# A change to a kernel

A Trainium2 kernel in raw Bass. Each change is traced through the code before it is run; then its result is given, and at the end why.

## The inputs

From the reference program:

~~~python
kernel_name = 'mk_audio_tower_d2_tok_audfeat256_r4_0c0dd4'
~~~

The reference program's inputs, by name, type and shape:

~~~text
x: float32 [64, 375, 16]
L0_tok_W: float32 [64, 256]
L0_tok_b: float32 [64]
L0_tok_gamma: float32 [64]
L0_tok_beta: float32 [64]
L0_attn_Wq: float32 [64, 64]
L0_attn_Wk: float32 [32, 64]
L0_attn_Wv: float32 [32, 64]
L0_attn_Wo: float32 [64, 64]
L0_ffn_gate_w: float32 [64, 8]
L0_ffn_gate_b: float32 [8]
L0_ffn_W1: float32 [8, 64, 128]
L0_ffn_b1: float32 [8, 128]
L0_ffn_W2: float32 [8, 128, 64]
L0_ffn_b2: float32 [8, 64]
L1_attn_x_mix: float32 [6, 64]
L1_attn_W_r: float32 [64, 64]
L1_attn_W_k: float32 [64, 64]
L1_attn_W_v: float32 [64, 64]
L1_attn_W_o: float32 [64, 64]
L1_attn_A_w: float32 [64, 64]
L1_attn_B_w: float32 [64, 64]
L1_attn_b_w: float32 [64]
L1_attn_A_a: float32 [64, 64]
L1_attn_B_a: float32 [64, 64]
L1_attn_b_a: float32 [64]
L1_attn_A_g: float32 [64, 128]
L1_attn_B_g: float32 [128, 64]
L1_attn_k_k: float32 [64]
L1_attn_k_a: float32 [64]
L1_attn_r_k: float32 [64]
L1_attn_gn_w: float32 [64]
L1_attn_gn_b: float32 [64]
L1_ffn_route_id: int32 [64]
L1_ffn_Wi: float32 [128, 64]
L1_ffn_bi: float32 [128]
L1_ffn_Wr: float32 [2, 16, 128, 128]
L1_ffn_br: float32 [2, 16, 128]
L1_ffn_Ws: float32 [2, 1, 128, 128]
L1_ffn_bs: float32 [2, 1, 128]
L1_ffn_Wo: float32 [64, 128]
L1_ffn_bo: float32 [64]
~~~

## The kernel

This version passes the check below. Parts that the changes do not touch are left out, as marked.

~~~python
import numpy as np
import concourse.bass as bass
from concourse import mybir
from contextlib import ExitStack
B, S_IN, F_IN = 64, 375, 16
PATCH, STRIDE, D = 16, 8, 64
T = (S_IN - PATCH) // STRIDE + 1
NH, NKV, HD = 8, 4, 8
E, HID = 8, 128
NR = 16
NL = 2
C = 4
PP = B // 2 // C
W = PP * T
LEVELS = (2, 4, 8, 16)
GT = 120
GROUPS_OF_TOKENS = W // GT
RT = 2 * GROUPS_OF_TOKENS
DECAY = -0.6065306597126334
SS_SCALE = 2.0 ** 20
NEG = -1.0e30
GROUPS = [
    [("tokA", 64), ("tokB", 64), ("mean", 128), ("cent", 128), ("vecs", 36)],
    [("wq", 128), ("wqr", 128), ("wk", 128), ("wkr", 128), ("wv", 2 * NKV * HD), ("cosq", T), ("sinq", T),
     ("cosk", T), ("sink", T), ("headmask", NH), ("identf", 128), ("wo", 128)],
    [("gw", 2 * E), ("gb", E), ("desc", E), ("b1", E), ("w1", E * HID), ("w2", E * D), ("b2", 128)],
    [("Wr", 128), ("Wk", 128), ("Wvf", 128), ("Aw", 128), ("Bw", 128), ("Aa", 128), ("Ba", 128),
# ... lines 28 to 31 left out
COL, GROUP_OF, N_CONST = {}, {}, 0
GROUP_RANGE = []
for _g, _names in enumerate(GROUPS):
    _start = N_CONST
    for _n, _w in _names:
        COL[_n] = (N_CONST, _w)
        GROUP_OF[_n] = _g
        N_CONST += _w
    GROUP_RANGE.append((_start, N_CONST))
VECS = ["tok_b", "gamma", "beta", "b_w", "b_a", "k_k", "k_a", "r_k", "gn_w", "gn_b", "bi", "bo",
        "eps_ln", "eps_gn", "zero", "ten_ln2", "mix0", "mix1", "mix2", "mix3", "mix4", "mix5", "eidx", "shared",
        "cw_mid", "cw_low", "rb_mid", "rb_low", "feat0", "feat1", "tok0", "tok1", "tok", "early0", "early1"]
H_, N_ = 0, W
def slot(i):
    return i * W
Q_, KX_, VD_ = 5 * W, 8 * W, 16 * W
PB_ = VD_ + PP * 2 * NKV * 18
PT_ = PB_ + 512
XT_ = PT_ + 512
CH = T + 1
PH, HW = PP // 2, W // 2
CW_PARTS = ((0, 0, GT), (2, 0, GT), (1, 0, HW - GT), (1, HW - GT, GT))
HG = NH // 2
PT_COL, PV_COL = HG * T, HG * T + 256
M4_, L_, TT_, U_, Y_ = slot(11), slot(9), slot(3), slot(19), slot(3)
KR_ = slot(1)
X_, VT_, LT_, TB_, SA_ = ((slot(5), slot(7)), (slot(1), slot(17)), (slot(10), slot(15)),
                               (slot(5), slot(7)), (slot(5), slot(19)))
WG1_ = slot(19) + PP * D
ARENA = WG1_ + 2 * PP * 128
CW_ = slot(13) + 160
G_ = (slot(6), slot(17))
SEMS = """rb_steps r_steps g_steps cst0 cst1 cst2 cst3 cst4 cst_bf ids psum0 init oneka rb_split
r_id r_oh wsI wsum
tok_mm tok_y h0 ln_xc ln_sq ln_var ln_log ln_rs ln_out
q_mm q_mul q_sum k_mm k_mul k_sum kx v_mm vd s_mm s_max s_sub s_exp pt_mm pt_ev pv_mm o_rec att
attT_mm attT wo_mm h1
gate_mm g_sub g_exp cw cwT_mm c_hi c_r c_mid cwT b2_mm b2_add
# ... lines 70 to 74 left out
LNS = ["lt", "l1", "l2", "l3", "gn", "l4"]
SEMS += [f"x{c}" for c in range(C)] + [f"wg{l}_{c}" for l in range(NL) for c in range(C)]
LAG = 2
def schedule():
    order = []
    def stage(*steps):
        for name, i in steps:
            order.extend((name, i, c) for c in range(C))
    def norm(k):
        stage(("mean", k), ("var", k))
    stage(("tok", 0))
    norm(0)
    norm(1)
    stage(("q", 0), ("k", 0), ("v", 0), ("s", 0), ("e", 0))
    units = [(i, c) for i in range(PP) for c in range(C)]
    for n in range(len(units) + LAG):
        if n < len(units):
            i, c = units[n]
            order.append(("t", i, c))
        if 1 <= n <= len(units):
            i, c = units[n - 1]
            order.append(("pv", i, c))
            if i < PP - 1:
                order.append(("s", i + 1, c))
        if n >= LAG:
            i, c = units[n - LAG]
            if i < PP - 1:
                order.append(("e", i + 1, c))
    stage(("attT", 0), ("wo", 0))
    norm(2)
    stage(("gate", 0))
    order.append(("top2", 0, 0))
    stage(("hid", 0), ("hid", 1), ("cwT", 0), ("cw2", 0), ("b2", 0), ("cb", 0), ("y", 0))
    for i in range(1, E):
        stage(("cb", i))
        if i + 1 < E:
            stage(("hid", i + 1))
        stage(("y", i))
    norm(3)
# ... lines 114 to 128 left out
ORDER = schedule()
COUNT = {}
for _name, _i, _c in ORDER:
    COUNT[_name, _i, _c] = 1 + sum(1 for key in COUNT if key[0] == _name)
def audio_tower(nc, xT, consts, masks_bf, route, wr, out):
    fp32, bf16, i32 = mybir.dt.float32, mybir.dt.bfloat16, mybir.dt.int32
    ALU, ACT, AX = mybir.AluOpType, mybir.ActivationFunctionType, mybir.AxisListType
    ctx = ExitStack()
    with ctx:
        def sb(name, shape, dt):
            return ctx.enter_context(nc.sbuf_tensor(name, shape, dt))
        sem = {n: ctx.enter_context(nc.semaphore(n)) for n in SEMS}
        K = sb("K", [128, N_CONST], fp32)
        KB = sb("KB", [128, 128 + T + E * 128], bf16)
        arena = sb("arena", [128, C, ARENA], fp32)
        WG0 = sb("WG0", [128, B, 128], fp32)
        rid = sb("rid", [1, B], i32)
        ride = sb("ride", [1, B], i32)
        ridb = sb("ridb", [3 * (NR + 1), B], i32)
        oneh = sb("oneh", [3 * (NR + 1), B], bf16)
        rb_split = sb("rb_split", [3 * (NR + 1), 2, NL * 128], bf16)
        smax = sb("smax", [128, C, NH], fp32)
        orec = sb("orec", [128, C, NH], fp32)
        oneka = sb("oneka", [128, 1], fp32)
        PS = ctx.enter_context(nc.psum_tensor("PS", [128, 2 * C, 512], fp32))
        def k(name, lo=0, hi=None, p0=0, p1=128):
            o, w = COL[name]
            return K[p0:p1, o + lo:o + (w if hi is None else hi)]
        def vec(name):
            o = COL["vecs"][0] + VECS.index(name)
            return K[:, o:o + 1]
        def a(c, off, n=W, p0=0, p1=128):
            return arena[p0:p1, c, off:off + n]
        def pair(ap, t=T):
            return ap.rearrange("q (p t) -> q p t", t=t)
        def bank(c, b, n=W, lo=0, p0=0, p1=128):
            return PS[p0:p1, 2 * c + b, lo:lo + n]
        def twin(c, lo=0):
            return PS[:, 2 * c:2 * c + 2, lo:lo + HW]
        def both(c, n=W):
            return PS[:, 2 * c:2 * c + 2, 0:n]
        def over_pairs(ap, n=PP):
            return ap.unsqueeze(1).broadcast_to([ap.shape[0], n, ap.shape[1]])
        def half(c, off, j, lo, n, rows=T):
            return arena[64 * j:64 * j + rows, c, off + lo:off + lo + n]
        def halves(ap):
            return ap.rearrange("q (b w) -> q b w", b=2)
        def to_bank(c, b, n, j, i, rows):
            return PS[64 * j:64 * j + rows, 2 * c + b, n * i:n * i + n]
        def kr(c):
            return a(c, KR_, 2 * W).rearrange("q (p u t) -> q p u t", u=2, t=T)
        def m2(c):
            return a(c, M4_, 4 * W).rearrange("q (p u t) -> q p u t", u=4, t=T)[:, :, 2, :]
        def values_of(c, hh):
            vd = a(c, VD_, PP * 2 * NKV * 18, 64 * hh, 64 * hh + 64).rearrange("q (x u) -> q x u", u=18)
            source = bank(c, 0, 512, 0, 64 * hh, 64 * hh + 64).rearrange("q (x d) -> q x d", d=HD)
            return vd[:, :, 9 * hh:9 * hh + HD], vd[:, :, 9 * hh + HD], source
        def gate(r, n=C * RT * E):
            return a(0, slot(14) + C * RT * E * r, n)
        def part_bf(c, i):
            return a(c, slot(i), W // 2).bitcast(bf16)
        rtmp = a(0, ARENA - 4 * B, 4 * B, 0, 1).rearrange("q (r b) -> q r b", b=B)
        identb, maskb, selb = KB[:, 0:128], KB[:, 128:128 + T], KB[:, 128 + T:]
        LN_EXP = "natural_log_exp_and_others"
        NORM_SLOTS = {p: (slot(2), slot(3)) for p in LNS}
# ... lines 194 to 196 left out
        def _(sp):
            def load_consts(g):
                lo, hi = GROUP_RANGE[g]
                sp.dma_start(K[:, lo:hi], consts[:, lo:hi]).then_inc(sem[f"cst{g}"], 16)
            load_consts(0)
            for c in range(C):
                sp.dma_start(a(c, XT_, 2 * PP * CH), xT[:, c, :]).then_inc(sem[f"x{c}"], 16)
            sp.dma_start(rid[:], route[0:1, :]).then_inc(sem["ids"], 16)
            sp.dma_start(ridb[:], route[0:1, :].broadcast_to([3 * (NR + 1), B])).then_inc(sem["ids"], 16)
            load_consts(1)
            sp.dma_start(KB[:], masks_bf).then_inc(sem["cst_bf"], 16)
            for g in (4, 2, 3):
                load_consts(g)
            sp.wait_ge(sem["r_id"], 1)
            for l in range(NL):
                for c in range(C):
                    if l == 1:
                        sp.wait_ge(sem["h1"], c + 1)
                    for j in range(2):
                        for i in range(PP):
                            b = 32 * j + PP * c + i
                            e = sp.value_load(ride[0:1, b:b + 1], min_val=0, max_val=NR)
                            n = PP * j + i
                            dst = WG0[:, 2 * PP * c + n, :] if l == 0 else a(c, WG1_ + 128 * n, 128)
                            sp.dma_start(dst, wr[:, bass.ds(e * 128 + l * (NR + 1) * 128, 128)]).then_inc(
                                sem[f"wg{l}_{c}"], 16)
            for c in range(C):
                sp.wait_ge(sem["fo"], c + 1)
                sp.dma_start(out[:, c * W:(c + 1) * W], a(c, slot(6))).then_inc(sem["out_done"], 16)
            sp.wait_ge(sem["out_done"], 16 * C)
        @block.gpsimd
        def _(pool):
            g = nc.gpsimd
            for c in range(C):
                g.memset(a(c, PB_, 512), 1.0)
                g.memset(a(c, VD_, PP * 2 * NKV * 18), 0.0).then_inc(sem["init"], 1)
            def shared_plus_identity():
                pool.wait_ge(sem["cst4"], 16)
                pool.wait_ge(sem["cst1"], 16)
                for l in range(NL):
                    ws = k("Ws", 128 * l, 128 * l + 128)
                    g.tensor_tensor(ws, ws, k("identf"), ALU.add).then_inc(sem["wsI"], 1)
            def add_shared(l, c):
                pool.wait_ge(sem["wsI"], l + 1)
                pool.wait_ge(sem[f"wg{l}_{c}"], 16 * 2 * PP)
                w = WG0[:, 2 * PP * c:2 * PP * (c + 1), :] if l == 0 else a(c, WG1_, 2 * PP * 128).rearrange(
                    "q (b n) -> q b n", n=128)
                shared = k("Ws", 128 * l, 128 * l + 128).unsqueeze(1).broadcast_to([128, 2 * PP, 128])
                g.tensor_tensor(w, w, shared, ALU.add).then_inc(sem["wsum"], 1)
            for name, i, c in ORDER:
                n = COUNT[name, i, c]
                if name == "q":
                    pool.wait_ge(sem["q_mul"], n)
                    g.tensor_tensor(a(c, Q_), a(c, Q_), a(c, slot(3)), ALU.add).then_inc(sem["q_sum"], 1)
                elif name == "k":
                    pool.wait_ge(sem["k_mul"], n)
                    g.tensor_tensor(a(c, slot(4)), a(c, slot(4)), a(c, PT_), ALU.add).then_inc(sem["k_sum"], 1)
                elif name == "s":
                    pool.wait_ge(sem["k_sum"], COUNT["k", 0, c])
                    g.tensor_tensor(a(c, KX_ + i * W).rearrange("q (h t) -> q h t", t=T),
                                    a(c, slot(4) + i * T, T).unsqueeze(1).broadcast_to([128, NH, T]),
                                    k("headmask").unsqueeze(2).broadcast_to([128, NH, T]), ALU.mult).then_inc(sem["kx"], 1)
                    if (i, c) == (PP - 1, C - 1):
                        shared_plus_identity()
                        for cc in range(C):
                            add_shared(0, cc)
                elif name == "y":
                    pool.wait_ge(sem["y_mul"], n)
                    if i:
                        pool.wait_ge(sem["acc"], COUNT["y", i - 1, c])
                    g.tensor_tensor(a(c, H_), a(c, H_), a(c, slot(3 + i % 2)), ALU.add).then_inc(sem["acc"], 1)
                elif name == "mixes":
                    pool.wait_ge(sem["xa"], n)
                    for u in (4, 5):
                        last = g.tensor_tensor(a(c, slot(3 + u)), a(c, slot(3 + u)), a(c, N_), ALU.add)
# ... lines 272 to 277 left out
                elif name == "m":
# ... lines 279 to 281 left out
                    m4 = a(c, M4_, 4 * W).rearrange("q (p u t) -> q p u t", u=4, t=T)[:, p0:p1]
                    g.tensor_tensor(tt[:, :, 0, :], pair(a(c, L_))[:, p0:p1], over_pairs(k("negm1"), PP // 2), ALU.mult)
                    g.tensor_tensor(tt[:, :, 1, :], m4[:, :, 2, :], over_pairs(k("negm1T"), PP // 2),
                                    ALU.mult).then_inc(sem["lv1"], 1)
# ... lines 286 to 294 left out
        def _(act):
            s = nc.scalar
            loaded = [None]
            def tables(name):
                if loaded[0] != name:
                    s.preload_act_table_set(name)
                    loaded[0] = name
            tables(LN_EXP)
            act.wait_ge(sem["cst0"], 16)
            for name, i, c in ORDER:
# ... lines 305 to 321 left out
                    else:
                        s.activation(halves(a(c, sq)), twin(c, HW), ACT.Ln, bias=vec("eps_ln")).then_inc(sem["ln_log"], 1)
                    act.wait_ge(sem["ln_log"], n)
                    s.activation(a(c, sq), a(c, sq), ACT.Exp, scale=-0.5).then_inc(sem["ln_rs"], 1)
                elif name == "v":
                    if c == 0:
                        act.wait_ge(sem["init"], C)
                    act.wait_ge(sem["v_mm"], n)
                    to, ones, source = values_of(c, 1)
                    s.copy(ones, vec("tok")[64:128, :].broadcast_to([64, PP * 2 * NKV]))
                    s.activation(to, source, ACT.Copy, scale=vec("tok")[64:128, :]).then_inc(sem["vd_hi"], 1)
                elif name == "e":
                    pb = a(c, PB_, 512).rearrange("q (h t) -> q h t", t=64)[:, :, 0:T]
                    tables(LN_EXP)
                    act.wait_ge(sem["s_sub"], COUNT["s", i, c])
                    s.activation(pb, pb, ACT.Exp).then_inc(sem["s_exp"], 1)
                elif name == "t":
                    act.wait_ge(sem["pt_mm"], n)
                    s.copy(a(c, PT_, 512).rearrange("q (b r t) -> q b r t", b=2, t=64)[:, :, :, 0:T],
                           PS[:, 2 * c:2 * c + 2, PT_COL:PT_COL + 256].rearrange("q b (r t) -> q b r t", t=64)[:, :, :, 0:T]
                           ).then_inc(sem["pt_ev"], 1)
                elif name == "attT":
                    act.wait_ge(sem["attT_mm"], n)
                    s.copy(a(c, slot(4)), bank(c, 0)).then_inc(sem["attT"], 1)
                elif name == "top2":
                    tables(LN_EXP)
                    act.wait_ge(sem["g_sub"], n)
                    s.activation(gate(0), gate(0), ACT.Exp).then_inc(sem["g_exp"], 1)
                elif name == "cwT":
                    act.wait_ge(sem["cwT_mm"], n)
                    s.copy(part_bf(c, 10), bank(c, 1)).then_inc(sem["c_hi"], 1)
                elif name == "cw2":
                    act.wait_ge(sem["c_r"], n)
                    s.copy(part_bf(c, 11), a(c, slot(5))).then_inc(sem["c_mid"], 1)
                elif name == "hid":
                    tables("gelu_and_others")
                    act.wait_ge(sem["hid_mm"], n)
                    s.activation(halves(a(c, G_[i % 2], 2 * W)), both(c), ACT.Gelu,
                                 bias=k("b1", i, i + 1)).then_inc(sem["gelu"], 1)
                elif name == "cb":
                    act.wait_ge(sem["cwb_mm"], n)
                    s.copy(a(c, slot(8 + i % 2)), bank(c, 1)).then_inc(sem["cwb"], 1)
                elif name == "mixes":
                    act.wait_ge(sem["delta"], n)
# ... lines 366 to 368 left out
                elif name == "rk":
                    act.wait_ge(sem["rk_mm"], n)
                    s.copy(a(c, slot(9), 2 * W).rearrange("q (u b w) -> q u b w", u=2, b=2),
                           both(c).rearrange("q b (u w) -> q u b w", u=2)).then_inc(sem["rk"], 1)
                elif name == "vw":
                    tables("sigmoid_and_others")
                    act.wait_ge(sem["vw_mm"], n)
                    s.copy(halves(a(c, slot(11))), twin(c))
                    s.activation(halves(a(c, slot(12))), twin(c, HW), ACT.Tanh).then_inc(sem["vw"], 1)
                    act.wait_ge(sem["kk0"], n)
# ... lines 379 to 387 left out
                elif name == "gh":
                    tables("sigmoid_and_others")
                    act.wait_ge(sem["g_hid"], n)
                    s.activation(halves(a(c, slot(16), 2 * W)), both(c), ACT.Sigmoid).then_inc(sem["g_sig"], 1)
                elif name == "gg":
                    act.wait_ge(sem["gg_mm"], n)
                    s.copy(a(c, slot(16)), bank(c, 0)).then_inc(sem["gg"], 1)
                elif name == "kk":
                    tables(LN_EXP)
# ... lines 397 to 405 left out
                elif name == "kb":
                    act.wait_ge(sem["kk"], n)
                    s.copy(kr(c)[:, :, 0, 0:1], pair(a(c, slot(3)))[:, :, 0:1]).then_inc(sem["krb"], 1)
                elif name == "m":
                    act.wait_ge(sem["m_ev"], n)
# ... lines 411 to 430 left out
                elif name == "u":
                    act.wait_ge(sem["u_mm"], n)
                    s.copy(a(c, U_, 512), bank(c, 0, 512)).then_inc(sem["u_ev"], 1)
                elif name == "y2":
                    act.wait_ge(sem["ttb"], n)
                    act.wait_ge(sem["y_mm2"], n)
                    s.copy(a(c, Y_, 512), bank(c, 1, 512)).then_inc(sem["y_ev"], 1)
                elif name == "z":
                    act.wait_ge(sem["z_mm"], n)
# ... lines 440 to 443 left out
                elif name == "o":
                    act.wait_ge(sem["o_mm"], n)
                    s.copy(a(c, slot(9)), bank(c, 0)).then_inc(sem["o_ev"], 1)
                elif name == "f":
                    act.wait_ge(sem["f_mm"], n)
                    s.activation(halves(a(c, slot(2), 2 * W)), both(c), ACT.Relu, bias=vec("bi")).then_inc(sem["f_relu"], 1)
                elif name == "r":
                    act.wait_ge(sem["r_mm"], n)
                    s.activation(halves(a(c, slot(4 if i == 0 else 2), 2 * W)), both(c), ACT.Relu).then_inc(
                        sem["r_relu"], 1)
        @block.vector
        def _(dve):
# ... lines 456 to 475 left out
            def split_biases():
                rows = 3 * (NR + 1)
                dve.wait_ge(sem["cst4"], 16)
                rb = k("Rb", 0, NL * 128, 0, rows)
                hi, out_ = rb_split[:, 0, :], rb_split[:, 1, :]
                v.tensor_copy(hi, rb).then_inc(sem["rb_steps"], 1)
                dve.wait_ge(sem["rb_steps"], 1)
                v.scalar_tensor_tensor(out=rb, in0=hi, scalar=vec("rb_mid")[0:rows, :], in1=rb, op0=ALU.mult,
                                       op1=ALU.add).then_inc(sem["rb_steps"], 1)
                dve.wait_ge(sem["rb_steps"], 2)
                v.tensor_copy(hi, rb).then_inc(sem["rb_steps"], 1)
                dve.wait_ge(sem["rb_steps"], 3)
                v.scalar_tensor_tensor(out=out_, in0=hi, scalar=vec("rb_low")[0:rows, :], in1=rb, op0=ALU.mult,
                                       op1=ALU.add).then_inc(sem["rb_split"], 1)
            route_ids()
            small = RT * E
            for name, i, c in ORDER:
                n = COUNT[name, i, c]
                if name == "var":
# ... lines 495 to 510 left out
                    if LNS[i] == "l3":
                        d, x = pair(a(c, slot(2))), pair(a(c, N_))
                        dve.wait_ge(sem["ln_out"], n)
                        v.tensor_tensor(d[:, :, 1:T], x[:, :, 0:T - 1], x[:, :, 1:T], ALU.subtract)
                        v.tensor_scalar(d[:, :, 0:1], x[:, :, 0:1], -1.0, None, ALU.mult).then_inc(sem["delta"], 1)
                        dve.wait_ge(sem["delta"], c + 1)
# ... lines 517 to 520 left out
                elif name in ("q", "k"):
                    if c == 0:
                        dve.wait_ge(sem["cst1"], 16)
                    d0, d1 = (Q_, slot(3)) if name == "q" else (slot(4), PT_)
                    dve.wait_ge(sem[f"{name}_mm"], n)
                    for to, lo, angle in ((d0, 0, f"cos{name}"), (d1, HW, f"sin{name}")):
                        last = v.tensor_tensor(
                            a(c, to).rearrange("q (b p t) -> q b p t", b=2, t=T),
                            twin(c, lo).rearrange("q b (p t) -> q b p t", t=T),
                            k(angle).unsqueeze(1).unsqueeze(1).broadcast_to([128, 2, PH, T]), ALU.mult)
                    last.then_inc(sem[f"{name}_mul"], 1)
                elif name == "v":
                    if c == 0:
                        dve.wait_ge(sem["init"], C)
                    dve.wait_ge(sem["v_mm"], n)
                    to, ones, source = values_of(c, 0)
                    v.tensor_copy(ones, vec("tok")[0:64, :].broadcast_to([64, PP * 2 * NKV]))
                    v.tensor_scalar(to, source, vec("tok")[0:64, :], None, ALU.mult).then_inc(sem["vd"], 1)
                elif name == "s":
                    sc = both(c, HG * T).rearrange("q j (h t) -> q j h t", t=T)
                    mx = smax[:, c, :].rearrange("q (j h) -> q j h", h=HG)
                    dve.wait_ge(sem["s_mm"], n)
                    v.tensor_reduce(mx, sc, AX.X, ALU.max).then_inc(sem["s_max"], 1)
                    dve.wait_ge(sem["s_max"], n)
                    v.tensor_tensor(a(c, PB_, 512).rearrange("q (j h t) -> q j h t", j=2, t=64)[:, :, :, 0:T], sc,
                                    mx.unsqueeze(3).broadcast_to([128, 2, HG, T]), ALU.subtract).then_inc(sem["s_sub"], 1)
                elif name == "pv":
                    o = bank(c, 1, NKV * 18, PV_COL).rearrange("q (g h u) -> q g h u", h=2, u=HD + 1)
                    rec = orec[:, c, :].rearrange("q (g h) -> q g h", h=2).unsqueeze(3)
                    dve.wait_ge(sem["pv_mm"], n)
                    v.reciprocal(rec, o[:, :, :, HD:HD + 1]).then_inc(sem["o_rec"], 1)
                    dve.wait_ge(sem["o_rec"], n)
                    v.tensor_tensor(a(c, slot(2) + i * D, D).rearrange("q (g h d) -> q g h d", h=2, d=HD),
                                    o[:, :, :, 0:HD], rec.broadcast_to([128, NKV, 2, HD]), ALU.mult).then_inc(sem["att"], 1)
                    if (i, c) == (PP // 2, 0):
                        split_biases()
                elif name == "wo":
                    dve.wait_ge(sem["wo_mm"], n)
                    v.tensor_tensor(halves(a(c, H_)), halves(a(c, H_)), twin(c), ALU.add).then_inc(sem["h1"], 1)
                elif name == "top2":
                    dve.wait_ge(sem["cst2"], 16)
                    dve.wait_ge(sem["gate_mm"], C)
                    steps = [0]
                    def step(instruction):
                        steps[0] += 1
                        instruction.then_inc(sem["g_steps"], 1)
                        dve.wait_ge(sem["g_steps"], steps[0])
                    def rows(r):
                        return gate(r).rearrange("q (r e) -> q r e", e=E)
                    def chunks(ap):
                        return ap.rearrange("q (c p e) -> q c p e", c=C, e=E)
                    def wide(ap):
                        return ap.unsqueeze(2).broadcast_to([128, C * RT, E])
                    prob, equal, first, rest = rows(0), rows(1), rows(2), rows(3)
                    top = gate(4, C * RT)
                    desc = k("desc").unsqueeze(1).broadcast_to([128, C * RT, E])
                    logits = PS.rearrange("q (c b) n -> q c b n", b=2)[:, :, 0, 0:small].rearrange(
                        "q c (p e) -> q c p e", e=E)
                    step(v.tensor_tensor(chunks(gate(0)), logits,
                                         k("gb").unsqueeze(1).unsqueeze(1).broadcast_to([128, C, RT, E]), ALU.add))
                    step(v.tensor_reduce(top, prob, AX.X, ALU.max))
                    v.tensor_tensor(prob, prob, wide(top), ALU.subtract).then_inc(sem["g_sub"], 1)
                    dve.wait_ge(sem["g_exp"], 1)
                    step(v.tensor_reduce(top, prob, AX.X, ALU.add))
# ... lines 585 to 596 left out
                    for cc in range(C):
                        def thrice(r):
                            return gate(r)[:, cc * small:(cc + 1) * small].rearrange(
                                "q (p e) -> q p e", e=E).unsqueeze(2).broadcast_to([128, RT, 3, E])
                        v.tensor_tensor(a(cc, CW_, 3 * small).rearrange("q (p r e) -> q p r e", r=3, e=E), thrice(1),
                                        thrice(0), ALU.mult).then_inc(sem["cw"], 1)
# ... lines 603 to 648 left out
                elif name == "kb":
# ... lines 650 to 656 left out
                    v.tensor_tensor(kr(c)[:, :, 0, 1:T], pair(a(c, slot(3)))[:, :, 1:T],
                                    pair(a(c, slot(13)))[:, :, 0:T - 1], ALU.mult).then_inc(sem["kr1"], 1)
                elif name == "bon":
                    dve.wait_ge(sem["bon_mm"], n)
# ... lines 661 to 673 left out
                elif name == "lx":
# ... lines 675 to 677 left out
                    v.tensor_tensor(x.rearrange("q j (p t) -> q j p t", t=T),
                                    pair(bank(c, 0)).unsqueeze(1).broadcast_to([128, 2, PP, T]),
                                    level.unsqueeze(2).broadcast_to([128, 2, PP, T]), ALU.mult).then_inc(sem["x_ev"], 1)
                elif name == "lt":
                    dve.wait_ge(sem["t_mm"], n)
                    if i < len(LEVELS) - 1:
                        tt = halves(a(c, TT_, 2 * W))
                        v.tensor_tensor(tt, tt, both(c), ALU.subtract).then_inc(sem["t_ev"], 1)
                    else:
                        tt = a(c, TT_, 2 * W).rearrange("q (p u t) -> q p u t", u=2, t=T)[:, :, 1, :]
                        v.tensor_tensor(tt, tt, pair(bank(c, 1)), ALU.subtract).then_inc(sem["t_ev"], 1)
                elif name == "w":
                    dve.wait_ge(sem["w_mm"], n)
                    v.tensor_tensor(a(c, Y_, 512), a(c, Y_, 512), bank(c, 1, 512), ALU.subtract).then_inc(sem["sa"], 1)
                    dve.wait_ge(sem["sa"], 2 * n - 1)
                    v.tensor_scalar(a(c, SA_[1], 512), a(c, Y_, 512), vec("tok1"), None, ALU.mult).then_inc(sem["sa"], 1)
# ... lines 694 to 701 left out
        def _(pe):
            def mm(o, l, r, start=True, stop=True):
                return nc.tensor.matmul(o, l, r, start=start, stop=stop)
            def two_tiles(o, l, r, start=True, stop=True):
                for j in range(2):
                    last = mm(o[64 * j:64 * j + 64], l[:, 64 * j:64 * j + 64], r, start=start, stop=stop)
                return last
            def m4(c, p, u):
                return a(c, M4_ + (4 * p + u) * T, T)
            def tt(c, p, u):
                return a(c, TT_ + (2 * p + u) * T, T)
            def four_tiles(c, lo, l, src):
                for row in range(2):
                    for col in range(2):
                        p0, p1 = 64 * row, 64 * row + 64
                        last = mm(bank(c, row, HW, lo, 64 * col, 64 * col + 64), l[p0:p1, p0:p1],
                                  a(c, src + HW * col, HW, p0, p1))
                return last
            def half_and_half(c, lo, l, src):
                for b in range(2):
                    last = two_tiles(bank(c, b, HW, lo), l, a(c, src + HW * b, HW))
                return last
            def turned(c, l, src0, src1):
                for b, src in ((0, src0), (1, src1)):
                    for j in range(2):
                        last = mm(bank(c, 0, HW, HW * b, 64 * j, 64 * j + 64), l, a(c, src + HW * j, HW))
                return last
            def at(p, j):
                return (j * PH + p % PH) * T
            pairs = [(i, j) for i in range(PP) for j in range(2)]
            quads = [(row, col) for row in range(2) for col in range(2)]
            pe.wait_ge(sem["psum0"], 1)
            pe.wait_ge(sem["cst0"], 16)
            for name, i, c in ORDER:
                n = COUNT[name, i, c]
                if name == "tok":
                    pe.wait_ge(sem[f"x{c}"], 16)
                    xt = a(c, XT_, 2 * PP * CH).rearrange("q (j p t) -> q j p t", j=2, t=CH)
                    for h in range(2):
                        to = bank(c, 0, W, 0, 64 * h, 64 * h + 64).rearrange("q (j p t) -> q j p t", j=2, t=T)
                        mm(to, k("tokA"), xt[:, :, PH * h:PH * h + PH, 0:T], stop=False)
                        last = mm(to, k("tokB"), xt[:, :, PH * h:PH * h + PH, 1:T + 1], start=False)
                    last.then_inc(sem["tok_mm"], 1)
                elif name == "mean":
# ... lines 746 to 769 left out
                elif name == "v":
                    pe.wait_ge(sem["k_mul"], n)
                    for p in range(PP):
                        for hh in range(2):
                            last = mm(PS[64 * hh:64 * hh + T, 2 * c, 64 * p:64 * p + 64], a(c, N_ + p * T, T), k("wv"))
                    last.then_inc(sem["v_mm"], 1)
                elif name == "s":
                    pe.wait_ge(sem["kx"], n)
                    if i == 0:
                        if c == 0:
                            pe.wait_ge(sem["cst_bf"], 16)
                        pe.wait_ge(sem["vd_hi"], c + 1)
                        pe.wait_ge(sem["q_sum"], COUNT["q", 0, c])
                        pe.wait_ge(sem["vd"], c + 1)
                    else:
                        pe.wait_ge(sem["att"], COUNT["pv", i - 1, c])
                    for j, h in quads:
                        rows = 64 * j, 64 * j + 64
                        mm(PS[64 * h:64 * h + 64, 2 * c + j, 0:HG * T].rearrange("q (h t) -> q h t", t=T),
                           identb[rows[0]:rows[1], rows[0]:rows[1]],
                           maskb[rows[0]:rows[1], :].unsqueeze(1).broadcast_to([64, HG, T]), stop=False)
                    for j, h in quads:
                        rows = 64 * j, 64 * j + 64
                        last = mm(PS[64 * h:64 * h + T, 2 * c + j, 0:HG * T], a(c, Q_ + i * T, T, *rows),
                                  a(c, KX_ + i * W + HG * T * h, HG * T, *rows), start=False)
                    last.then_inc(sem["s_mm"], 1)
                elif name == "t":
                    pe.wait_ge(sem["s_exp"], COUNT["e", i, c])
                    for g in range(NKV):
                        last = nc.tensor.transpose(bank(c, g // 2, 128, PT_COL + 128 * (g % 2)), a(c, PB_ + 128 * g, 128),
                                                   k("identf"))
                    last.then_inc(sem["pt_mm"], 1)
                elif name == "pv":
                    pe.wait_ge(sem["pt_ev"], COUNT["t", i, c])
                    for g in range(NKV):
                        for j in range(2):
                            last = mm(bank(c, 1, 18, PV_COL + 18 * g, 64 * j, 64 * j + T),
                                      a(c, PT_ + 256 * j + 128 * (g % 2) + 64 * (g // 2), T, 0, 64 + T),
                                      a(c, VD_ + (((j * PH + i % PH) * 2 + i // PH) * NKV + g) * 18, 18, 0, 64 + T))
                    last.then_inc(sem["pv_mm"], 1)
                elif name == "attT":
                    pe.wait_ge(sem["att"], COUNT["pv", PP - 1, c])
                    for q in range(PH):
                        for j, h in quads:
                            p = PH * h + q
                            last = mm(bank(c, 0, T, at(p, j), 64 * h, 64 * h + 64), a(c, slot(2) + p * D, D),
                                      k("identf", 64 * j, 64 * j + T))
                    last.then_inc(sem["attT_mm"], 1)
                elif name == "wo":
                    pe.wait_ge(sem["attT"], n)
                    four_tiles(c, 0, k("wo"), slot(4)).then_inc(sem["wo_mm"], 1)
                elif name == "gate":
                    if c == 0:
                        pe.wait_ge(sem["cst2"], 16)
                    pe.wait_ge(sem["ln_out"], COUNT["var", 2, c])
                    for g in range(GROUPS_OF_TOKENS):
                        last = mm(bank(c, 0, 2 * E, 2 * E * g, 0, GT), a(c, N_ + GT * g, GT), k("gw"))
                    last.then_inc(sem["gate_mm"], 1)
                elif name == "cwT":
                    pe.wait_ge(sem["cw"], n)
                    pe.wait_ge(sem["gelu"], COUNT["hid", 1, c])
                    for g, lo, hi in CW_PARTS:
                        j, to = divmod(GT * g + lo, HW)
                        for h in range(2):
                            last = mm(bank(c, 1, hi - lo, HW * h + to, 64 * j, 64 * j + 3 * E),
                                      a(c, CW_ + 3 * E * (2 * g + h), 3 * E, 0, GT), k("identf", lo, hi, 0, GT))
                    last.then_inc(sem["cwT_mm"], 1)
                elif name == "b2":
                    pe.wait_ge(sem["c_r"], n)
                    two_tiles(bank(c, 0), k("b2"), a(c, slot(5))).then_inc(sem["b2_mm"], 1)
                elif name == "hid":
# ... lines 841 to 847 left out
                    for j in range(2):
                        last = mm(bank(c, j), k("w1", i * HID, i * HID + HID, 64 * j, 64 * j + 64), half(c, N_, j, 0, W, 64))
                    last.then_inc(sem["hid_mm"], 1)
                elif name == "cb":
# ... lines 852 to 1012 left out
def shape_constants():
# ... lines 1014 to 1018 left out
    cos = np.tile(np.cos(emb).T, (2 * NH, 1)).astype(np.float32)
    sin = np.tile(np.sin(emb).T, (2 * NH, 1)).astype(np.float32)
    sign = np.tile(np.where(np.arange(HD) < HD // 2, -1.0, 1.0), 2 * NH)[:, None].astype(np.float32)
    sc = np.float32(1.0 / np.sqrt(HD))
# ... lines 1023 to 1030 left out
    z["desc"] = np.tile(float(E) - np.arange(E)[None, :], (128, 1))
    z["reset"] = np.tile((np.arange(W) % T != 0)[None, :], (128, 1))
# ... lines 1033 to 1048 left out
def kernel(**inputs):
# ... lines 1050 to 1055 left out
    def bd(m):
        o = np.zeros((128, 2 * m.shape[1]), np.float32)
        o[:64, :m.shape[1]] = m
        o[64:, m.shape[1]:] = m
        return o
    def dup(m):
        return np.concatenate([m, m], 0)
# ... lines 1063 to 1066 left out
    cst.update(
        tokA=wt[:, :128].T, tokB=wt[:, 128:].T, wq=bd(wq.T), wqr=bd(wq[rot].T), wk=bd(wk.T), wkr=bd(wk[rot].T),
        wv=bd(inp["L0_attn_Wv"].T), wo=bd(inp["L0_attn_Wo"].T), gw=bd(inp["L0_ffn_gate_w"]),
        gb=np.tile(inp["L0_ffn_gate_b"][None], (128, 1)), b1=inp["L0_ffn_b1"].T,
# ... lines 1071 to 1082 left out
        at = part * (NR + 1)
# ... lines 1084 to 1106 left out
        for n, rows in (("feat", D), ("tok", T), ("early", 32)):
# ... lines 1108 to 1122 left out
    args = [nc.dram_tensor(n, v.shape, _mybir.dt.from_np(v.dtype), kind="ExternalInput").ap() for n, v in arrays.items()]
    args.append(nc.dram_tensor("out", (128, C * W), _mybir.dt.float32, kind="ExternalOutput").ap())
# ... lines 1125 to 1129 left out
~~~

## The check

Each version is built for the chip and then run in the instruction-level simulator with its race detector on. The run must end, and the outputs must be finite and agree with the reference within bounds. A version can fail by a data race, a semaphore race, a deadlock, NaN or inf, wrong values, a read of memory that it has not written, or a refusal by the build. The simulator fills memory that was never written with NaN and refuses most reads of bytes that still belong to an earlier tile. The race detector takes semaphore waits and drains, with what follows from them, as order. Queue order serves between TensorE's matmuls and transposes, except in the row-tile case below; on another engine it does not order a compute instruction's write after an earlier compute instruction's read, whatever the distance. It also counts as data races, when nothing orders them, two engines on one PSUM bank and 32-partition quadrant, reads included; two matmuls from different row tiles of one tiling mode into one bank and quadrant; and two Pool instructions in which different Q7 cores both read or both write the same 16 partitions, the cores being counted from each operand's start partition. A wait on an engine's compute instruction covers its earlier compute instructions. Most reads of SBUF or PSUM bytes last written under another tensor's name are refused, padding included.

## Change 1, to the kernel above

~~~diff
--- before.py
+++ after.py
@@ -45,14 +45,14 @@
 def slot(i):
     return i * W
 Q_, KX_, VD_ = 5 * W, 8 * W, 16 * W
-PB_ = VD_ + PP * 2 * NKV * 18
-PT_ = PB_ + 512
-XT_ = PT_ + 512
+PB_, ATT_ = W, 6 * W
+PT_ = VD_ + PP * 2 * NKV * 18
+XT_ = PT_ + 1024
 CH = T + 1
 PH, HW = PP // 2, W // 2
 CW_PARTS = ((0, 0, GT), (2, 0, GT), (1, 0, HW - GT), (1, HW - GT, GT))
 HG = NH // 2
-PT_COL, PV_COL = HG * T, HG * T + 256
+UNITS = PP // 2
 M4_, L_, TT_, U_, Y_ = slot(11), slot(9), slot(3), slot(19), slot(3)
 KR_ = slot(1)
 X_, VT_, LT_, TB_, SA_ = ((slot(5), slot(7)), (slot(1), slot(17)), (slot(10), slot(15)),
@@ -86,7 +86,7 @@
     norm(0)
     norm(1)
     stage(("q", 0), ("k", 0), ("v", 0), ("s", 0), ("e", 0))
-    units = [(i, c) for i in range(PP) for c in range(C)]
+    units = [(i, c) for i in range(UNITS) for c in range(C)]
     for n in range(len(units) + LAG):
         if n < len(units):
             i, c = units[n]
@@ -94,11 +94,11 @@
         if 1 <= n <= len(units):
             i, c = units[n - 1]
             order.append(("pv", i, c))
-            if i < PP - 1:
+            if i < UNITS - 1:
                 order.append(("s", i + 1, c))
         if n >= LAG:
             i, c = units[n - LAG]
-            if i < PP - 1:
+            if i < UNITS - 1:
                 order.append(("e", i + 1, c))
     stage(("attT", 0), ("wo", 0))
     norm(2)
@@ -147,8 +147,8 @@
         ridb = sb("ridb", [3 * (NR + 1), B], i32)
         oneh = sb("oneh", [3 * (NR + 1), B], bf16)
         rb_split = sb("rb_split", [3 * (NR + 1), 2, NL * 128], bf16)
-        smax = sb("smax", [128, C, NH], fp32)
-        orec = sb("orec", [128, C, NH], fp32)
+        smax = sb("smax", [128, C, 2 * NH], fp32)
+        orec = sb("orec", [128, C, 2 * NH], fp32)
         oneka = sb("oneka", [128, 1], fp32)
         PS = ctx.enter_context(nc.psum_tensor("PS", [128, 2 * C, 512], fp32))
         def k(name, lo=0, hi=None, p0=0, p1=128):
@@ -228,7 +228,6 @@
         def _(pool):
             g = nc.gpsimd
             for c in range(C):
-                g.memset(a(c, PB_, 512), 1.0)
                 g.memset(a(c, VD_, PP * 2 * NKV * 18), 0.0).then_inc(sem["init"], 1)
             def shared_plus_identity():
                 pool.wait_ge(sem["cst4"], 16)
@@ -253,10 +252,11 @@
                     g.tensor_tensor(a(c, slot(4)), a(c, slot(4)), a(c, PT_), ALU.add).then_inc(sem["k_sum"], 1)
                 elif name == "s":
                     pool.wait_ge(sem["k_sum"], COUNT["k", 0, c])
-                    g.tensor_tensor(a(c, KX_ + i * W).rearrange("q (h t) -> q h t", t=T),
-                                    a(c, slot(4) + i * T, T).unsqueeze(1).broadcast_to([128, NH, T]),
-                                    k("headmask").unsqueeze(2).broadcast_to([128, NH, T]), ALU.mult).then_inc(sem["kx"], 1)
-                    if (i, c) == (PP - 1, C - 1):
+                    g.tensor_tensor(a(c, KX_ + 2 * i * W, 2 * W).rearrange("q (p h t) -> q p h t", p=2, t=T),
+                                    pair(a(c, slot(4) + 2 * i * T, 2 * T)).unsqueeze(2).broadcast_to([128, 2, NH, T]),
+                                    k("headmask").unsqueeze(1).unsqueeze(3).broadcast_to([128, 2, NH, T]),
+                                    ALU.mult).then_inc(sem["kx"], 1)
+                    if (i, c) == (UNITS - 1, C - 1):
                         shared_plus_identity()
                         for cc in range(C):
                             add_shared(0, cc)
@@ -331,15 +331,14 @@
                     s.copy(ones, vec("tok")[64:128, :].broadcast_to([64, PP * 2 * NKV]))
                     s.activation(to, source, ACT.Copy, scale=vec("tok")[64:128, :]).then_inc(sem["vd_hi"], 1)
                 elif name == "e":
-                    pb = a(c, PB_, 512).rearrange("q (h t) -> q h t", t=64)[:, :, 0:T]
+                    pb = a(c, PB_, 1024).rearrange("q (h t) -> q h t", t=64)[:, :, 0:T]
                     tables(LN_EXP)
                     act.wait_ge(sem["s_sub"], COUNT["s", i, c])
                     s.activation(pb, pb, ACT.Exp).then_inc(sem["s_exp"], 1)
                 elif name == "t":
                     act.wait_ge(sem["pt_mm"], n)
-                    s.copy(a(c, PT_, 512).rearrange("q (b r t) -> q b r t", b=2, t=64)[:, :, :, 0:T],
-                           PS[:, 2 * c:2 * c + 2, PT_COL:PT_COL + 256].rearrange("q b (r t) -> q b r t", t=64)[:, :, :, 0:T]
-                           ).then_inc(sem["pt_ev"], 1)
+                    s.copy(a(c, PT_, 1024).rearrange("q (b r t) -> q b r t", b=2, t=64)[:, :, :, 0:T],
+                           both(c, 512).rearrange("q b (r t) -> q b r t", t=64)[:, :, :, 0:T]).then_inc(sem["pt_ev"], 1)
                 elif name == "attT":
                     act.wait_ge(sem["attT_mm"], n)
                     s.copy(a(c, slot(4)), bank(c, 0)).then_inc(sem["attT"], 1)
@@ -537,22 +536,23 @@
                     v.tensor_copy(ones, vec("tok")[0:64, :].broadcast_to([64, PP * 2 * NKV]))
                     v.tensor_scalar(to, source, vec("tok")[0:64, :], None, ALU.mult).then_inc(sem["vd"], 1)
                 elif name == "s":
-                    sc = both(c, HG * T).rearrange("q j (h t) -> q j h t", t=T)
-                    mx = smax[:, c, :].rearrange("q (j h) -> q j h", h=HG)
+                    sc = both(c).rearrange("q j (h t) -> q j h t", t=T)
+                    mx = smax[:, c, :].rearrange("q (j h) -> q j h", j=2)
                     dve.wait_ge(sem["s_mm"], n)
                     v.tensor_reduce(mx, sc, AX.X, ALU.max).then_inc(sem["s_max"], 1)
                     dve.wait_ge(sem["s_max"], n)
-                    v.tensor_tensor(a(c, PB_, 512).rearrange("q (j h t) -> q j h t", j=2, t=64)[:, :, :, 0:T], sc,
-                                    mx.unsqueeze(3).broadcast_to([128, 2, HG, T]), ALU.subtract).then_inc(sem["s_sub"], 1)
+                    v.tensor_tensor(a(c, PB_, 1024).rearrange("q (j h t) -> q j h t", j=2, t=64)[:, :, :, 0:T], sc,
+                                    mx.unsqueeze(3).broadcast_to([128, 2, NH, T]), ALU.subtract).then_inc(sem["s_sub"], 1)
                 elif name == "pv":
-                    o = bank(c, 1, NKV * 18, PV_COL).rearrange("q (g h u) -> q g h u", h=2, u=HD + 1)
+                    o = bank(c, 1, 512).rearrange("q (g u) -> q g u", u=64)[:, :, T:T + 18].rearrange(
+                        "q g (h u) -> q g h u", u=HD + 1)
                     rec = orec[:, c, :].rearrange("q (g h) -> q g h", h=2).unsqueeze(3)
                     dve.wait_ge(sem["pv_mm"], n)
                     v.reciprocal(rec, o[:, :, :, HD:HD + 1]).then_inc(sem["o_rec"], 1)
                     dve.wait_ge(sem["o_rec"], n)
-                    v.tensor_tensor(a(c, slot(2) + i * D, D).rearrange("q (g h d) -> q g h d", h=2, d=HD),
-                                    o[:, :, :, 0:HD], rec.broadcast_to([128, NKV, 2, HD]), ALU.mult).then_inc(sem["att"], 1)
-                    if (i, c) == (PP // 2, 0):
+                    v.tensor_tensor(a(c, ATT_ + 2 * i * D, 2 * D).rearrange("q (g h d) -> q g h d", h=2, d=HD),
+                                    o[:, :, :, 0:HD], rec.broadcast_to([128, 2 * NKV, 2, HD]), ALU.mult).then_inc(sem["att"], 1)
+                    if (i, c) == (UNITS // 2, 0):
                         split_biases()
                 elif name == "wo":
                     dve.wait_ge(sem["wo_mm"], n)
@@ -785,34 +785,38 @@
                         pe.wait_ge(sem["att"], COUNT["pv", i - 1, c])
                     for j, h in quads:
                         rows = 64 * j, 64 * j + 64
-                        mm(PS[64 * h:64 * h + 64, 2 * c + j, 0:HG * T].rearrange("q (h t) -> q h t", t=T),
+                        mm(PS[64 * h:64 * h + 64, 2 * c + j, 0:W].rearrange("q (h t) -> q h t", t=T),
                            identb[rows[0]:rows[1], rows[0]:rows[1]],
-                           maskb[rows[0]:rows[1], :].unsqueeze(1).broadcast_to([64, HG, T]), stop=False)
-                    for j, h in quads:
-                        rows = 64 * j, 64 * j + 64
-                        last = mm(PS[64 * h:64 * h + T, 2 * c + j, 0:HG * T], a(c, Q_ + i * T, T, *rows),
-                                  a(c, KX_ + i * W + HG * T * h, HG * T, *rows), start=False)
+                           maskb[rows[0]:rows[1], :].unsqueeze(1).broadcast_to([64, NH, T]), stop=False)
+                    for p in range(2):
+                        for j, h in quads:
+                            rows = 64 * j, 64 * j + 64
+                            last = mm(PS[64 * h:64 * h + T, 2 * c + j, HG * T * p:HG * T * (p + 1)],
+                                      a(c, Q_ + (2 * i + p) * T, T, *rows),
+                                      a(c, KX_ + (2 * i + p) * W + HG * T * h, HG * T, *rows), start=False, stop=(p == 1))
                     last.then_inc(sem["s_mm"], 1)
                 elif name == "t":
                     pe.wait_ge(sem["s_exp"], COUNT["e", i, c])
-                    for g in range(NKV):
-                        last = nc.tensor.transpose(bank(c, g // 2, 128, PT_COL + 128 * (g % 2)), a(c, PB_ + 128 * g, 128),
-                                                   k("identf"))
+                    for b in range(2):
+                        for g in range(NKV):
+                            last = nc.tensor.transpose(bank(c, b, 128, 128 * g), a(c, PB_ + 512 * b + 128 * g, 128), k("identf"))
                     last.then_inc(sem["pt_mm"], 1)
                 elif name == "pv":
                     pe.wait_ge(sem["pt_ev"], COUNT["t", i, c])
-                    for g in range(NKV):
-                        for j in range(2):
-                            last = mm(bank(c, 1, 18, PV_COL + 18 * g, 64 * j, 64 * j + T),
-                                      a(c, PT_ + 256 * j + 128 * (g % 2) + 64 * (g // 2), T, 0, 64 + T),
-                                      a(c, VD_ + (((j * PH + i % PH) * 2 + i // PH) * NKV + g) * 18, 18, 0, 64 + T))
+                    for p in range(2):
+                        pp = 2 * i + p
+                        for g in range(NKV):
+                            for j in range(2):
+                                last = mm(bank(c, 1, 18, 64 * (NKV * p + g) + T, 64 * j, 64 * j + T),
+                                          a(c, PT_ + 512 * j + 256 * p + 128 * (g % 2) + 64 * (g // 2), T, 0, 64 + T),
+                                          a(c, VD_ + (((j * PH + pp % PH) * 2 + pp // PH) * NKV + g) * 18, 18, 0, 64 + T))
                     last.then_inc(sem["pv_mm"], 1)
                 elif name == "attT":
-                    pe.wait_ge(sem["att"], COUNT["pv", PP - 1, c])
+                    pe.wait_ge(sem["att"], COUNT["pv", UNITS - 1, c])
                     for q in range(PH):
                         for j, h in quads:
                             p = PH * h + q
-                            last = mm(bank(c, 0, T, at(p, j), 64 * h, 64 * h + 64), a(c, slot(2) + p * D, D),
+                            last = mm(bank(c, 0, T, at(p, j), 64 * h, 64 * h + 64), a(c, ATT_ + p * D, D),
                                       k("identf", 64 * j, 64 * j + T))
                     last.then_inc(sem["attT_mm"], 1)
                 elif name == "wo":
~~~

### Trace

1. The diff in order.
- Offsets: `PB_` moves to `W`, `ATT_` is new at `6 * W`, `PT_` moves to the end of VD, `XT_ = PT_ + 1024`, `UNITS = PP // 2`.
- Schedule: units run over `UNITS`, two pairs each.
- `smax` and `orec` widen to `2 * NH`.
- Pool: `g.memset(a(c, PB_, 512), 1.0)` is deleted; `s` builds two pairs of KX; the shared trigger becomes `(UNITS - 1, C - 1)`.
- ACT: `e` spans 1024 columns and `t` spans both banks, each taking only `0:T` of every 64-column block.
- DVE: `s` handles 8 score blocks per bank; `pv` reads its output from the gap columns; results go to `ATT_`.
- PE: `s` fills columns 0:W, `t` makes 8 transposes, `pv` writes at `64 * (NKV * p + g) + T`, `attT` reads `ATT_`.

2. Sizes. T = 359 // 8 + 1 = 45, PP = 8, W = 360, HW = 180, UNITS = 4. VD is 5760..6912, PT is 6912..7936, XT stays at 7936. PB is 360..1384, covering slot 1 (which is `N_`), slot 2, and slot 3 up to 1384. ATT is 2160..2672, in slots 6 and 7. Q is 1800..2160 and KX is 2880..5760, so neither overlaps ATT. `smax` and `orec` grow by 64 bytes per partition each, which is small.

3. Does the first DVE write of PB hit live readers of `N_` or slot 3? PE reads `N_` in `v`. PE `s` comes later in its queue, and DVE waits on `s_mm`, which covers the earlier matmuls. Pool reads slot 3 in `q`; PE `s` at i = 0 waits `sem["q_sum"]` before it raises `s_mm`. Both orders exist.

4. Pool in `s`: i = 0 writes KX offsets 0..720, i = 2 writes 1440..2160, i = 3 writes 2160..2880. The source pairs are `slot(4) + 2 * i * T`, ending at 8T = 360. Each operand is SBUF with shape [128, 2, 8, 45]. PE waits `kx` per unit. The k path uses `PT_` (6912..7272) as scratch; Pool reads it before `k_sum`, and kx follows the wait on `k_sum`, so the ACT write of PT is ordered later through `s_mm`, `s_sub`, `s_exp` and `pt_mm`.

5. PE scores. The mask matmul starts the group over columns 0..360 of bank 2c+j, for the 64 partitions of h. p = 0 accumulates at 0..180 and p = 1 at 180..360, both with `start=False`. Every start in one bank and quadrant precedes its accumulations, so no bits are cleared midway. Bank j sees only row tile j. The p = 0 matmuls have stop False; the Trainium skill (PSUM page) says `last_mm` has no observable effect, so columns 0..180 still hold mask plus product.

6. Reuse of banks and small tensors across units. Transposes overwrite the scores after `s_exp`, which implies that `s_sub` has finished reading. PE `pv` waits `pt_ev`, so ACT has left both banks. PE `s` for i + 1 waits `att` of i, so DVE has left bank 1. `smax` is rewritten after `s_mm` of i + 1, behind `t` of i and hence `s_sub` of i. `orec` is rewritten after `pv_mm` of i + 1, behind `att` of i. ACT rewrites PT after `pt_mm` of i + 1, behind `pv` of i. The middle unit i = 2 and the last unit i = 3 follow the same chain; counts come from `COUNT`, and `attT` waits `COUNT["pv", UNITS - 1, c]`.

7. PV indexing. PB block 4p + head of bank j is transposed in 128-column block 2p + g % 2, with head group g // 2 as column half. The PT offset `512 * j + 256 * p + 128 * (g % 2) + 64 * (g // 2)` matches. The output is 64 * (4p + g) + 45, 18 wide: the first is 45..63, the last 493..511. It fits the gap and the bank. For the last unit pp = 6, 7, and VD indices stay below 64 blocks.

8. What stands in PB's gap columns now that the memset of 1.0 is gone? DVE and ACT write only `[:, :, :, 0:T]` or `[:, :, 0:T]`. The transposes read full 128-column blocks. For columns 872..1383, used by bank 1, the gaps from 1080 up lie in slot 3, last written by the q product `a(c, to)` with `sinq`. They are written, under the name arena, so no unwritten read appears there. In `pv` the gap rows 45..63 of PT meet the zeroed VD rows 45..63, harmless while the contents are finite.

9. Where else do the gap values go? DVE `pv` takes all 128 partitions of bank 1, while PE `pv` writes only `64 * j, 64 * j + T`. Rows 45..63 and 109..127 of the PV columns keep whatever was there. Formerly those columns (436..508) lay outside the transposes, ending at 436. Now `bank(c, b, 128, 128 * g)` covers columns 0..512 on all 128 rows. So row r, column q in a block holds PB[partition q, gap column r]. The PSUM page states that data on a quadrant's inactive partitions stays untouched by a matmul, so `pv` does not replace it.

10. Can such a value be zero where DVE takes the reciprocal? The denominators are at columns 53 and 62 of each 64-column block. Slot 3 starts at 1080 and is laid out `(b p t)` with t = 45, so column 1125 has t = 0. Relative to PB it is 765; 765 - 512 = 253, giving bank 1, transpose g = 1, row 125. 765 % 64 = 61, inside a gap, so no score overwrites it. Row 125 is outside 64..108, so PV leaves it alone. Its content is a rotated q projection times `sinq` at t = 0. The printed builder has `sin = np.tile(np.sin(emb).T, ...)`; the line forming `emb` is left out, but a rotary angle at position 0 is zero and sin(0) = 0. The product is therefore 0 on every partition. Column 1305 (t = 0 again, relative 945, gap index 49) repeats this at row 49.

11. Effect. `v.reciprocal(rec, o[:, :, :, HD:HD + 1])` gives inf on row 125 for the denominators in that block. The multiply by `o[:, :, :, 0:HD]` on that row uses the same column 1125 from other partitions, also 0, so 0 × inf = NaN enters ATT. `attT` contracts all 128 partitions of `a(c, ATT_ + p * D, D)` with `identf` columns; NaN × 0 is NaN, so real attention outputs are contaminated, then `wo` and the residual. Nothing between writes row 125.

12. Remaining places. ATT's slots 6 and 7 are reused by gelu after `hid_mm`, which is later on PE than `attT`. `split_biases` fires at (2, 0), which exists. The WG1 DMA over 7352 onward waits `h1`, after attention. No race or cycle shows.

13. Weighing: ordering and indexing close, while the deleted ones-fill plus transposes over the PV gap rows put a zero under a reciprocal in the first unit, on every schedule. The only reliance is on angle 0 at the first position. The forecast is inf, then NaN.

Verdict before the run: it produces NaN or inf (chance of passing: 8 in 100).

### Result

The version produced NaN or inf.

~~~text
NonfiniteError: orec has 64 nonfinite elements, 0.390625%
~~~

## Trying a fix

Step 10 found it: rows 125 and 49, four denominators each, make 8 infinities per 2048-element `orec` slice, exactly 0.390625%; the message's 64 implies twice `orec`'s 8192 entries. Ones must fill PB's gaps after the old readers finish; behind DVE's `s_mm` wait they have.

~~~diff
--- before.py
+++ after.py
@@ -542,4 +542,6 @@
                     v.tensor_reduce(mx, sc, AX.X, ALU.max).then_inc(sem["s_max"], 1)
                     dve.wait_ge(sem["s_max"], n)
+                    if i == 0:
+                        v.memset(a(c, PB_, 1024).rearrange("q (h t) -> q h t", t=64)[:, :, T:64], 1.0)
                     v.tensor_tensor(a(c, PB_, 1024).rearrange("q (j h t) -> q j h t", j=2, t=64)[:, :, :, 0:T], sc,
                                     mx.unsqueeze(3).broadcast_to([128, 2, NH, T]), ALU.subtract).then_inc(sem["s_sub"], 1)
~~~

The fill gives every transposed gap row 1.0, so its reciprocal is 1. `s_mm` orders it after the readers of `N_` and slot 3; `s_sub` and `s_exp` carry it to the transposes. Later score writes and exponentials use only columns 0:T, so one fill per chunk lasts. No semaphore count or space total moves. The remaining risk is a race or a later slot reuse that the first error hid. Chance of passing: 83 in 100.

The patched version passed the check.

The pass confirms that 1.0 in the gap columns removes the failure; that the zero came from `sinq` still rests on the left-out `emb` line. The patched version was not run on a chip. The patch cures the fault and undoes no order. The early Pool fill stays deleted: DVE now runs one `memset` per chunk between maximum and subtraction. "Ones must fill PB's gaps" is too strong: another finite nonzero value avoids 1/0 too. The message's counts fit one chunk's multiply operand, `rec.broadcast_to([128, 2 * NKV, 2, HD])`: it has 128 × 8 × 2 × 8 = 16384 elements, and each of the 8 infinities stands in it `HD` = 8 times, which makes 64.

## Why change 1 failed

The deciding rule is arithmetic in the code: a reciprocal over all 128 rows, whose result is then read on all 128 rows, needs a nonzero value in the padding rows too. The Trainium skill's PSUM page adds that a matmul leaves the data on a quadrant's inactive partitions untouched.

Before the change, PB's gaps held 1.0 from the Pool fill, and `PV_COL` = 436 began where the transposes ended, so no transposed padding reached the denominators. What the rows that `pv` leaves unwritten held there instead is not shown in the printed lines.

A chip would likely be harmed too.

The trace in hindsight. The forecast was right, by the real cause. Steps 8 to 10 decided it.

Step 2 is false in "64 bytes per partition each": `[128, C, NH]` to `[128, C, 2 * NH]` adds 4 × 8 × 4 = 128 bytes. Nothing depends on it.

Step 10 rested on the left-out line that forms `emb`; the reported share and the pass of the patched version support that guess without proving it. Step 11's NaN in `attT` lies after the reported stop and was not run. No second fault showed.

To carry over. When a change removes a fill or moves a padded buffer onto reused scratch, follow the padding columns through full-width transposes to the rows a narrower matmul leaves unwritten, and check what a full-partition reciprocal finds there.
